# A change to a kernel

A Trainium2 kernel in Tile for eight cores. Each change is traced through the code before it is run; then its result is given, and at the end why.

## The kernel

This version passes the check below. Lines that stand in the diff are not repeated here, as marked.

~~~python
# ... lines 1 to 6 stand in the diff
OP = mybir.AluOpType
AX = mybir.AxisListType
P = 128
D = 256
H = 16
HD = 16
NB = 2
def input_shard_spec():
    return {
        "x": (("core_a", "core_b", "hbm"), None, None),
        "ctx_1024": (("core_a", "core_b", "hbm"), None, None),
    }
def kernel(tc, ins, outs):
    nc = tc.nc
# ... lines 21 to 398 stand in the diff
~~~

## The check

Each version is built for the chip and then run in the instruction-level simulator with its race detector on. The run must end, and the outputs must be finite and agree with the reference within bounds. A version can fail by a data race, a semaphore race, a deadlock, NaN or inf, wrong values, a read of memory that it has not written, or a refusal by the build. The simulator fills memory that was never written with NaN and refuses most reads of bytes that still belong to an earlier tile. Tile gives a tile its slot at its first write; tiles of one tag take their slots in the order in which the code first writes them, while other ready work may be reordered; a deadlock over slots is found when the kernel is built. The race detector takes semaphore waits and drains, with what follows from them, as order. Queue order serves between TensorE's matmuls and transposes, except in the row-tile case below; on another engine it does not order a compute instruction's write after an earlier compute instruction's read, whatever the distance. It also counts as data races, when nothing orders them, two engines on one PSUM bank and 32-partition quadrant, reads included; two matmuls from different row tiles of one tiling mode into one bank and quadrant; and two Pool instructions in which different Q7 cores both read or both write the same 16 partitions, the cores being counted from each operand's start partition. A wait on an engine's compute instruction covers its earlier compute instructions. Most reads of SBUF or PSUM bytes last written under another tensor's name are refused, padding included.

## Change 1, to the kernel above

~~~diff
--- before.py
+++ after.py
@@ -1,6 +1,10 @@
 import concourse.bass as bass
 from concourse import mybir
-from concourse.kernels.custom_comms.mesh import tile_mesh_allgather_device
+from concourse.libnrt import (
+    PhysicalAddress,
+    get_dma_mask_from_physical,
+    logical_to_physical_core_id,
+)
 F32 = mybir.dt.float32
 BF = mybir.dt.bfloat16
 AF = mybir.ActivationFunctionType
@@ -21,378 +25,385 @@
     out = outs[0]
     nc.scalar.preload_act_table_set("natural_log_exp_and_others")
     with tc.sbuf_pool(name="const", bufs=1) as cp, tc.sbuf_pool(
-        name="work", bufs=2
-    ) as wp, tc.sbuf_pool(name="pp", bufs=6) as pp, tc.psum_pool(
+        name="work", bufs=4
+    ) as wp, tc.sbuf_pool(name="pp", bufs=8) as pp, tc.psum_pool(
         name="ps", bufs=2
     ) as ps, tc.psum_pool(name="po", bufs=2) as po, tc.psum_pool(name="pm", bufs=2) as pm:
-        x_sb = cp.tile([P, 4, D], BF, name="x_sb")
-        xv = ins["x"].rearrange("b (t p) d -> p (b t) d", p=P)
-        nc.sync.dma_start(out=x_sb[:, 0:2, :], in_=xv[:, 0:2, :])
-        w_qkv = cp.tile([P, 2, 288], BF, name="w_qkv")
-        nc.scalar.dma_start(
-            out=w_qkv[:], in_=ins["L0_attn_w_attn"].rearrange("(c p) n -> p c n", p=P)
-        )
-        nc.sync.dma_start(out=x_sb[:, 2:4, :], in_=xv[:, 2:4, :])
-        c_sb = cp.tile([P, 4, D], BF, name="c_sb")
-        cv = ins["ctx_1024"].rearrange("b (t p) d -> p (b t) d", p=P)
-        nc.scalar.dma_start(out=c_sb[:], in_=cv[:])
-        w_p1 = cp.tile([P, 2, D], BF, name="w_p1")
-        w_q2 = cp.tile([P, 2, D], BF, name="w_q2")
-        w_kv2 = cp.tile([P, 2, 2 * D], BF, name="w_kv2")
-        w_p2 = cp.tile([P, 2, D], BF, name="w_p2")
-        w_f = cp.tile([P, 2, D], BF, name="w_f")
-        for eng, t, nm in (
-            (nc.sync, w_kv2, "L0_xattn_Wkv"),
-            (nc.sync, w_p1, "L0_attn_w_proj"),
-            (nc.sync, w_q2, "L0_xattn_Wq"),
-            (nc.sync, w_p2, "L0_xattn_Wproj"),
-            (nc.sync, w_f, "L0_ffn_weights"),
-        ):
-            eng.dma_start(out=t[:], in_=ins[nm].rearrange("(c p) n -> p c n", p=P))
-        gq = cp.tile([P, 1], BF, name="gq")
-        gk = cp.tile([P, 1], BF, name="gk")
-        for t, nm in ((gq, "L0_xattn_q_gamma"), (gk, "L0_xattn_k_gamma")):
-            for j in range(8):
-                nc.gpsimd.dma_start(
-                    out=t[16 * j : 16 * j + 16, :],
-                    in_=ins[nm].rearrange("(d o) -> d o", o=1),
-                )
-        f_sc = cp.tile([P, 2], BF, name="f_sc")
-        nc.gpsimd.dma_start(
-            out=f_sc[:], in_=ins["L0_ffn_scale"].rearrange("(c p) -> p c", p=P),
-            allow_slow_non_contiguous=True,
-        )
-        f_b = cp.tile([1, D], BF, name="f_b")
-        nc.gpsimd.dma_start(out=f_b[:], in_=ins["L0_ffn_bias"].rearrange("(o d) -> o d", o=1))
-        ident = cp.tile([P, P], BF, name="ident")
-        nc.vector.memset(ident[:], 1.0)
-        nc.gpsimd.affine_select(
-            out=ident[:], in_=ident[:], pattern=[[-1, P]], compare_op=OP.is_equal,
-            fill=0.0, base=0, channel_multiplier=1,
-        )
-        blk8 = cp.tile([P, 8], F32, name="blk8")
-        nc.vector.memset(blk8[:], 1.0)
-        nc.gpsimd.affine_select(
-            out=blk8[:], in_=blk8[:], pattern=[[-16, 8]], compare_op=OP.is_ge,
-            fill=0.0, base=0, channel_multiplier=1,
-        )
-        nc.gpsimd.affine_select(
-            out=blk8[:], in_=blk8[:], pattern=[[16, 8]], compare_op=OP.is_ge,
-            fill=0.0, base=15, channel_multiplier=-1,
-        )
-        blkc = cp.tile([P, 2, H], BF, name="blkc")
-        nc.vector.memset(blkc[:], 0.0)
+        every = cp.tile([P, 8, 4, D], BF, name="every")
+        nc.vector.memset(every[:], 0.0)
+        with tc.collective(
+            replica_groups=[list(range(8))], shared_outs=[every[:]], sems=4
+        ) as cc:
+            body(tc, nc, ins, out, cc, every, cp, wp, pp, ps, po, pm)
+def body(tc, nc, ins, out, cc, every, cp, wp, pp, ps, po, pm):
+    x_sb = cp.tile([P, 4, D], BF, name="x_sb")
+    xv = ins["x"].rearrange("b (t p) d -> p (b t) d", p=P)
+    w_qkv = cp.tile([P, 2, 288], BF, name="w_qkv")
+    c_sb = cp.tile([P, 4, D], BF, name="c_sb")
+    cv = ins["ctx_1024"].rearrange("b (t p) d -> p (b t) d", p=P)
+    w_p1 = cp.tile([P, 2, D], BF, name="w_p1")
+    w_q2 = cp.tile([P, 2, D], BF, name="w_q2")
+    w_kv2 = cp.tile([P, 2, 2 * D], BF, name="w_kv2")
+    w_p2 = cp.tile([P, 2, D], BF, name="w_p2")
+    w_f = cp.tile([P, 2, D], BF, name="w_f")
+    g2 = cp.tile([1, 2, HD], BF, name="g2")
+    f_sc = cp.tile([1, D], BF, name="f_sc")
+    f_b = cp.tile([1, D], BF, name="f_b")
+    def wload(eng, t, nm):
+        eng.dma_start(out=t[:], in_=ins[nm].rearrange("(c p) n -> p c n", p=P))
+    def row(eng, dst, nm):
+        eng.dma_start(out=dst, in_=ins[nm].rearrange("(o d) -> o d", o=1))
+    nc.sync.dma_start(out=x_sb[:, 0:2, :], in_=xv[:, 0:2, :])
+    wload(nc.scalar, w_qkv, "L0_attn_w_attn")
+    nc.sync.dma_start(out=x_sb[:, 2:4, :], in_=xv[:, 2:4, :])
+    nc.scalar.dma_start(out=c_sb[:], in_=cv[:])
+    wload(nc.sync, w_kv2, "L0_xattn_Wkv")
+    row(nc.sync, g2[:, 0, :], "L0_xattn_q_gamma")
+    row(nc.scalar, g2[:, 1, :], "L0_xattn_k_gamma")
+    wload(nc.sync, w_p1, "L0_attn_w_proj")
+    wload(nc.sync, w_q2, "L0_xattn_Wq")
+    wload(nc.sync, w_f, "L0_ffn_weights")
+    wload(nc.sync, w_p2, "L0_xattn_Wproj")
+    row(nc.sync, f_sc[:], "L0_ffn_scale")
+    row(nc.sync, f_b[:], "L0_ffn_bias")
+    ident = cp.tile([P, P], BF, name="ident")
+    nc.gpsimd.memset(ident[:], 1.0)
+    nc.gpsimd.affine_select(
+        out=ident[:], in_=ident[:], pattern=[[-1, P]], compare_op=OP.is_equal,
+        fill=0.0, base=0, channel_multiplier=1,
+    )
+    blk8 = cp.tile([P, 8], F32, name="blk8")
+    nc.gpsimd.memset(blk8[:], 1.0)
+    nc.gpsimd.affine_select(
+        out=blk8[:], in_=blk8[:], pattern=[[-16, 8]], compare_op=OP.is_ge,
+        fill=0.0, base=0, channel_multiplier=1,
+    )
+    nc.gpsimd.affine_select(
+        out=blk8[:], in_=blk8[:], pattern=[[16, 8]], compare_op=OP.is_ge,
+        fill=0.0, base=15, channel_multiplier=-1,
+    )
+    meo = cp.tile([P, 2], F32, name="meo")
+    b8 = blk8[:].rearrange("p (j e) -> p e j", e=2)
+    nc.vector.tensor_reduce(out=meo[:], in_=b8, axis=AX.X, op=OP.add)
+    blkc = cp.tile([P, 2, H], BF, name="blkc")
+    nc.vector.memset(blkc[:], 0.0)
+    for c in range(2):
+        nc.vector.tensor_scalar(
+            out=blkc[:, c, 8 * c : 8 * c + 8], in0=blk8[:], scalar1=1.0 / HD,
+            scalar2=None, op0=OP.mult,
+        )
+    ones = cp.tile([1, P], BF, name="ones")
+    nc.vector.memset(ones[:], 1.0)
+    one32 = cp.tile([1, 1], F32, name="one32")
+    nc.vector.memset(one32[:], 1.0)
+    eps6 = cp.tile([P, 1], F32, name="eps6")
+    nc.vector.memset(eps6[:], 1e-6)
+    wk_rep = cp.tile([P, 2, P], BF, name="wk_rep")
+    for c in range(2):
+        nc.vector.tensor_copy(
+            out=wk_rep[:, c, :].rearrange("p (j d) -> p j d", d=HD),
+            in_=w_qkv[:, c, 256:272].unsqueeze(1).to_broadcast([P, 8, HD]),
+        )
+    def mm_tile():
+        return pm.tile([P, 512], F32, name="mm", tag="mm")
+    def mm_tile_bf():
+        return pm.tile([P, 1024], BF, name="mmb", tag="mm")
+    def transposed(srcs, dst, evac):
+        tp = mm_tile_bf()
+        n = len(srcs)
+        v = tp[:, 0 : 2 * n * P].rearrange("p (c n) -> p c n", c=2)
+        for t, src in enumerate(srcs):
+            for c in range(2):
+                nc.tensor.transpose(
+                    v[:, c, t * P : (t + 1) * P], src[:, c * P : (c + 1) * P], ident[:]
+                )
+        evac(out=dst, in_=v)
+    def proj_T(w, c0, srcT, n):
+        qp = mm_tile()
+        qv = qp[:, 0 : 2 * n].rearrange("p (c n) -> p c n", c=2)
+        for c in range(2):
+            for k in range(2):
+                nc.tensor.matmul(
+                    qv[:, c, :], lhsT=w[:, k, c0 + c * P : c0 + (c + 1) * P],
+                    rhs=srcT[:, k, :], start=(k == 0), stop=(k == 1),
+                )
+        return qv
+    qT1, ke1, ko1, v1 = {}, {}, {}, {}
+    def self_proj(b):
+        xT = cp.tile([P, 2, 256], BF, name=f"xT{b}")
+        transposed([x_sb[:, 2 * b + i, :] for i in range(2)], xT[:], nc.vector.tensor_copy)
+        kp = mm_tile()
+        for k in range(2):
+            nc.tensor.matmul(
+                kp[:, 0:256], lhsT=wk_rep[:, k, :], rhs=xT[:, k, :],
+                start=(k == 0), stop=(k == 1),
+            )
+        ke = cp.tile([P, 256], BF, name=f"ke1{b}")
+        ko = cp.tile([P, 256], BF, name=f"ko1{b}")
+        nc.vector.tensor_scalar(out=ke[:], in0=kp[:, 0:256], scalar1=meo[:, 0:1], scalar2=None, op0=OP.mult)
+        nc.vector.tensor_scalar(out=ko[:], in0=kp[:, 0:256], scalar1=meo[:, 1:2], scalar2=None, op0=OP.mult)
+        qv = proj_T(w_qkv, 0, xT, 256)
+        q = cp.tile([P, 2, 256], BF, name=f"qT1{b}")
+        nc.scalar.copy(out=q[:], in_=qv)
+        vp = mm_tile()
+        for tt in range(2):
+            for k in range(2):
+                nc.tensor.matmul(
+                    vp[:, tt * 16 : tt * 16 + 16], lhsT=xT[:, k, tt * P : (tt + 1) * P],
+                    rhs=w_qkv[:, k, 272:288], start=(k == 0), stop=(k == 1),
+                )
+        v = cp.tile([P, 2, 17], BF, name=f"v1{b}")
+        nc.gpsimd.memset(v[:], 1.0)
+        nc.vector.tensor_copy(
+            out=v[:, :, 0:16], in_=vp[:, 0:32].rearrange("p (t d) -> p t d", t=2)
+        )
+        qT1[b], ke1[b], ko1[b], v1[b] = q, ke, ko, v
+    def rms_rstd(srcT, nt, tag):
+        sq = wp.tile([P, 2, nt * P], BF, name="sq", tag="sq" + tag)
+        nc.gpsimd.tensor_tensor(out=sq[:], in0=srcT, in1=srcT, op=OP.mult)
+        sp = mm_tile()
+        for tt in range(nt):
+            for c in range(2):
+                nc.tensor.matmul(
+                    sp[:, tt * 16 : tt * 16 + 16], lhsT=sq[:, c, tt * P : (tt + 1) * P],
+                    rhs=blkc[:, c, :], start=(c == 0), stop=(c == 1),
+                )
+        lnv = wp.tile([P, nt * H], F32, name="lnv", tag="lnv" + tag)
+        nc.scalar.activation(out=lnv[:], in_=sp[:, 0 : nt * H], func=AF.Ln, bias=eps6[:])
+        rs = wp.tile([P, nt * H], BF, name="rs", tag="rs" + tag)
+        nc.scalar.activation(out=rs[:], in_=lnv[:], func=AF.Exp, scale=-0.5)
+        rx = wp.tile([P, nt, 2, P], BF, name="rx", tag="rx" + tag)
+        nc.gpsimd.tensor_copy(
+            out=rx[:].rearrange("p t c (h d) -> p (t c h) d", d=HD),
+            in_=rs[:].unsqueeze(2).to_broadcast([P, nt * H, HD]),
+        )
+        rp = mm_tile()
+        rv = rp[:, 0 : 2 * nt * P].rearrange("p (c n) -> p c n", c=2)
+        for tt in range(nt):
+            for c in range(2):
+                nc.tensor.matmul(
+                    rv[:, c, tt * P : (tt + 1) * P], lhsT=rx[:, tt, c, :], rhs=ident[:],
+                    start=True, stop=True,
+                )
+        return rv
+    gmeo = cp.tile([P, 2], F32, name="gmeo")
+    def gamma_prep():
+        grow = cp.tile([1, 8, HD], F32, name="grow")
+        gpr = cp.tile([1, HD], F32, name="gpr")
+        nc.vector.tensor_tensor(out=gpr[:], in0=g2[:, 0, :], in1=g2[:, 1, :], op=OP.mult)
+        nc.vector.tensor_copy(out=grow[:], in_=gpr[:].unsqueeze(1).to_broadcast([1, 8, HD]))
+        gp = mm_tile()
+        nc.tensor.matmul(
+            gp[:, 0:1], lhsT=grow[:].rearrange("o j d -> o (j d)"), rhs=one32[:],
+            start=True, stop=True,
+        )
+        gcol = cp.tile([P, 1], F32, name="gcol")
+        nc.vector.tensor_copy(out=gcol[:], in_=gp[:, 0:1])
+        nc.vector.tensor_scalar(
+            out=gmeo[:], in0=meo[:], scalar1=gcol[:], scalar2=None, op0=OP.mult
+        )
+    ke2, ko2, v2 = {}, {}, {}
+    def ctx_side(b):
+        cT = cp.tile([P, 2, 256], BF, name=f"cT{b}")
+        transposed([c_sb[:, 2 * b + i, :] for i in range(2)], cT[:], nc.vector.tensor_copy)
+        kv = proj_T(w_kv2, 0, cT, 256)
+        ksb = wp.tile([P, 2, 256], BF, name="ksb", tag="ksb")
+        nc.vector.tensor_copy(out=ksb[:], in_=kv)
+        rv = rms_rstd(ksb[:], 2, "k")
+        kh = wp.tile([P, 2, 256], BF, name="kh", tag="kh")
+        nc.vector.tensor_tensor(out=kh[:], in0=ksb[:], in1=rv, op=OP.mult)
+        ke = cp.tile([P, 2, 256], BF, name=f"ke2{b}")
+        ko = cp.tile([P, 2, 256], BF, name=f"ko2{b}")
+        nc.vector.tensor_scalar(out=ke[:], in0=kh[:], scalar1=gmeo[:, 0:1], scalar2=None, op0=OP.mult)
+        nc.vector.tensor_scalar(out=ko[:], in0=kh[:], scalar1=gmeo[:, 1:2], scalar2=None, op0=OP.mult)
+        v = cp.tile([P, 2, H, 17], BF, name=f"v2{b}")
+        nc.gpsimd.memset(v[:], 1.0)
+        vp = mm_tile()
+        for tt in range(2):
+            for k in range(2):
+                nc.tensor.matmul(
+                    vp[:, tt * 256 : tt * 256 + 256], lhsT=cT[:, k, tt * P : (tt + 1) * P],
+                    rhs=w_kv2[:, k, 256:512], start=(k == 0), stop=(k == 1),
+                )
+        nc.vector.tensor_copy(
+            out=v[:, :, :, 0:16], in_=vp[:].rearrange("p (t h d) -> p t h d", t=2, d=HD)
+        )
+        ke2[b], ko2[b], v2[b] = ke, ko, v
+    wfT = cp.tile([P, 2, D], BF, name="wfT")
+    def ffn_prep():
+        sp = mm_tile()
+        for c in range(2):
+            nc.tensor.matmul(
+                sp[:, c : c + 1], lhsT=f_sc[:, c * P : (c + 1) * P], rhs=ones[:, 0:1],
+                start=True, stop=True,
+            )
+        fsc32 = cp.tile([P, 2], F32, name="fsc32")
+        nc.vector.tensor_copy(out=fsc32[:], in_=sp[:, 0:2])
+        ws = cp.tile([P, 2, D], BF, name="ws")
+        nc.vector.tensor_scalar(
+            out=ws[:], in0=w_f[:], scalar1=0.0, scalar2=2.0, op0=OP.is_ge, op1=OP.mult
+        )
+        ws2 = cp.tile([P, 2, D], BF, name="ws2")
         for c in range(2):
             nc.vector.tensor_scalar(
-                out=blkc[:, c, 8 * c : 8 * c + 8], in0=blk8[:], scalar1=1.0 / HD,
-                scalar2=None, op0=OP.mult,
+                out=ws2[:, c, :], in0=ws[:, c, :], scalar1=1.0, scalar2=fsc32[:, c : c + 1],
+                op0=OP.subtract, op1=OP.mult,
             )
-        meo = cp.tile([P, 2], F32, name="meo")
-        b8 = blk8[:].rearrange("p (j e) -> p e j", e=2)
-        nc.vector.tensor_reduce(out=meo[:], in_=b8, axis=AX.X, op=OP.add)
-        gam = cp.tile([P, 1], F32, name="gam")
-        nc.vector.tensor_tensor(out=gam[:], in0=gq[:], in1=gk[:], op=OP.mult)
-        gmeo = cp.tile([P, 2], F32, name="gmeo")
+        transposed([ws2[:, 0, :], ws2[:, 1, :]], wfT[:], nc.vector.tensor_copy)
+    def ln_apply(r, dst):
+        st = wp.tile([P, 6], F32, name="st", tag="st")
+        nc.vector.bn_stats(out=st[:], in_=r)
+        mv = wp.tile([P, 2], F32, name="mv", tag="mv")
+        nc.vector.bn_aggr(out=mv[:], in_=st[:])
+        rstd = wp.tile([P, 1], F32, name="rstd", tag="rstd")
+        nc.gpsimd.tensor_scalar(
+            out=rstd[:], in0=mv[:, 1:2], scalar1=1e-5, scalar2=-0.5, op0=OP.add, op1=OP.pow
+        )
         nc.vector.tensor_scalar(
-            out=gmeo[:], in0=meo[:], scalar1=gam[:], scalar2=None, op0=OP.mult
-        )
-        ones = cp.tile([1, P], BF, name="ones")
-        nc.vector.memset(ones[:], 1.0)
-        eps5 = cp.tile([P, 1], F32, name="eps5")
-        nc.vector.memset(eps5[:], 1e-5)
-        eps6 = cp.tile([P, 1], F32, name="eps6")
-        nc.vector.memset(eps6[:], 1e-6)
-        wk_rep = cp.tile([P, 2, P], BF, name="wk_rep")
-        for c in range(2):
-            nc.vector.tensor_copy(
-                out=wk_rep[:, c, :].rearrange("p (j d) -> p j d", d=HD),
-                in_=w_qkv[:, c, 256:272].unsqueeze(1).to_broadcast([P, 8, HD]),
+            out=dst, in0=r, scalar1=mv[:, 0:1], scalar2=rstd[:], op0=OP.subtract, op1=OP.mult
+        )
+    x1 = [cp.tile([P, D], BF, name=f"x1_{t}") for t in range(4)]
+    x2 = [cp.tile([P, D], BF, name=f"x2_{t}") for t in range(4)]
+    out_sb = cp.tile([P, 4, D], BF, name="out_sb")
+    def finish(o, t, w_p, res, dst):
+        ov = o[:, 0 : H * 17].rearrange("p (h e) -> p h e", e=17)
+        linv = wp.tile([P, H], F32, name="linv", tag="linv")
+        nc.vector.reciprocal(out=linv[:], in_=ov[:, :, 16])
+        y = wp.tile([P, D], BF, name="y", tag="y")
+        nc.vector.tensor_tensor(
+            out=y[:].rearrange("p (h d) -> p h d", d=HD), in0=ov[:, :, 0:16],
+            in1=linv[:].unsqueeze(2).to_broadcast([P, H, HD]), op=OP.mult,
+        )
+        yT = wp.tile([P, 2, P], BF, name="yT", tag="yT")
+        transposed([y[:]], yT[:], nc.vector.tensor_copy)
+        pr = mm_tile()
+        nc.tensor.matmul(pr[:, 0:D], lhsT=ident[:], rhs=res, start=True, stop=False)
+        for k in range(2):
+            nc.tensor.matmul(
+                pr[:, 0:D], lhsT=yT[:, k, :], rhs=w_p[:, k, :], start=False, stop=(k == 1)
             )
-        def mm_tile():
-            return pm.tile([P, 512], F32, name="mm", tag="mm")
-        def mm_tile_bf():
-            return pm.tile([P, 1024], BF, name="mmb", tag="mm")
-        def transpose_tokens(src, dst, t0, nt, evac):
-            tp = mm_tile_bf()
-            v = tp[:, 0 : 2 * nt * P].rearrange("p (c n) -> p c n", c=2)
-            for t in range(nt):
+        ln_apply(pr[:, 0:D], dst)
+    def attention(qt, kts, q, ke, ko, vx, causal):
+        o = po.tile([P, 512], F32, name="o", tag="o")
+        n = 0
+        for kt in kts:
+            for g in range(2):
+                s = ps.tile([P, 2, 4, P], F32, name="s", tag="s")
                 for c in range(2):
-                    nc.tensor.transpose(
-                        v[:, c, t * P : (t + 1) * P],
-                        src(t0 + t)[:, c * P : (c + 1) * P],
-                        ident[:],
-                    )
-            evac(out=dst, in_=v)
-        xT, qT1, ke1, ko1, v1 = [], [], [], [], []
-        for b in range(NB):
-            t = cp.tile([P, 2, 256], BF, name=f"xT{b}")
-            transpose_tokens(
-                lambda i: x_sb[:, i, :], t[:], 2 * b, 2,
-                nc.vector.tensor_copy if b == 0 else nc.scalar.copy,
-            )
-            xT.append(t)
-            qp = mm_tile()
-            qv = qp[:].rearrange("p (c n) -> p c n", c=2)
-            for c in range(2):
-                for k in range(2):
-                    nc.tensor.matmul(
-                        qv[:, c, :], lhsT=w_qkv[:, k, c * P : (c + 1) * P], rhs=t[:, k, :],
-                        start=(k == 0), stop=(k == 1),
-                    )
-            q = cp.tile([P, 2, 256], BF, name=f"qT1{b}")
-            nc.scalar.copy(out=q[:], in_=qv)
-            qT1.append(q)
-            kp = mm_tile()
-            for k in range(2):
-                nc.tensor.matmul(
-                    kp[:, 0:256], lhsT=wk_rep[:, k, :], rhs=t[:, k, :],
-                    start=(k == 0), stop=(k == 1),
-                )
-            ke = cp.tile([P, 256], BF, name=f"ke1{b}")
-            ko = cp.tile([P, 256], BF, name=f"ko1{b}")
-            nc.vector.tensor_scalar(out=ke[:], in0=kp[:, 0:256], scalar1=meo[:, 0:1], scalar2=None, op0=OP.mult)
-            nc.vector.tensor_scalar(out=ko[:], in0=kp[:, 0:256], scalar1=meo[:, 1:2], scalar2=None, op0=OP.mult)
-            ke1.append(ke)
-            ko1.append(ko)
-            vp = mm_tile()
-            for tt in range(2):
-                for k in range(2):
-                    nc.tensor.matmul(
-                        vp[:, tt * 16 : tt * 16 + 16], lhsT=t[:, k, tt * P : (tt + 1) * P],
-                        rhs=w_qkv[:, k, 272:288], start=(k == 0), stop=(k == 1),
-                    )
-            v = cp.tile([P, 2, 17], BF, name=f"v1{b}")
-            nc.vector.memset(v[:], 1.0)
-            nc.vector.tensor_copy(
-                out=v[:, :, 0:16], in_=vp[:, 0:32].rearrange("p (t d) -> p t d", t=2)
-            )
-            v1.append(v)
-        def rms_rstd(sb, srcT, sq_eng):
-            sq = wp.tile([P, 2, 256], BF, name="sq", tag="sq")
-            sq_eng.tensor_tensor(out=sq[:], in0=srcT, in1=srcT, op=OP.mult)
-            sp = mm_tile()
-            for tt in range(2):
-                for c in range(2):
-                    nc.tensor.matmul(
-                        sp[:, tt * 16 : tt * 16 + 16], lhsT=sq[:, c, tt * P : (tt + 1) * P],
-                        rhs=blkc[:, c, :], start=(c == 0), stop=(c == 1),
-                    )
-            lnv = wp.tile([P, 2 * H], F32, name="lnv", tag="lnv")
-            nc.scalar.activation(out=lnv[:], in_=sp[:, 0 : 2 * H], func=AF.Ln, bias=eps6[:])
-            rs = wp.tile([P, 2, H], BF, name="rs", tag="rs")
-            nc.scalar.activation(
-                out=rs[:].rearrange("p t h -> p (t h)"), in_=lnv[:], func=AF.Exp, scale=-0.5
-            )
-            rx = wp.tile([P, 2, 2, P], BF, name="rx", tag="rx")
-            nc.gpsimd.tensor_copy(
-                out=rx[:].rearrange("p t c (h d) -> p (t c h) d", d=HD),
-                in_=rs[:].rearrange("p t h -> p (t h)").unsqueeze(2).to_broadcast([P, 2 * H, HD]),
-            )
-            rp = mm_tile()
-            rv = rp[:].rearrange("p (c n) -> p c n", c=2)
-            for tt in range(2):
-                for c in range(2):
-                    nc.tensor.matmul(
-                        rv[:, c, tt * P : (tt + 1) * P], lhsT=rx[:, tt, c, :], rhs=ident[:],
-                        start=True, stop=True,
-                    )
-            return rv
-        def proj_T(w, c0, srcT):
-            qp = mm_tile()
-            qv = qp[:].rearrange("p (c n) -> p c n", c=2)
-            for c in range(2):
-                for k in range(2):
-                    nc.tensor.matmul(
-                        qv[:, c, :], lhsT=w[:, k, c0 + c * P : c0 + (c + 1) * P],
-                        rhs=srcT[:, k, :], start=(k == 0), stop=(k == 1),
-                    )
-            return qv
-        ke2, ko2, v2 = [], [], []
-        def ctx_side(b):
-            cT = cp.tile([P, 2, 256], BF, name=f"cT{b}")
-            transpose_tokens(lambda i: c_sb[:, i, :], cT[:], 2 * b, 2, nc.vector.tensor_copy)
-            kv = proj_T(w_kv2, 0, cT)
-            ksb = wp.tile([P, 2, 256], BF, name="ksb", tag="ksb")
-            nc.vector.tensor_copy(out=ksb[:], in_=kv)
-            rv = rms_rstd(None, ksb[:], nc.gpsimd)
-            kh = wp.tile([P, 2, 256], BF, name="kh", tag="kh")
-            nc.vector.tensor_tensor(out=kh[:], in0=ksb[:], in1=rv, op=OP.mult)
-            ke = cp.tile([P, 2, 256], BF, name=f"ke2{b}")
-            ko = cp.tile([P, 2, 256], BF, name=f"ko2{b}")
-            nc.vector.tensor_scalar(out=ke[:], in0=kh[:], scalar1=gmeo[:, 0:1], scalar2=None, op0=OP.mult)
-            nc.vector.tensor_scalar(out=ko[:], in0=kh[:], scalar1=gmeo[:, 1:2], scalar2=None, op0=OP.mult)
-            ke2.append(ke)
-            ko2.append(ko)
-            v = cp.tile([P, 2, H, 17], BF, name=f"v2{b}")
-            nc.gpsimd.memset(v[:], 1.0)
-            for tt in range(2):
-                vp = mm_tile()
-                for k in range(2):
-                    nc.tensor.matmul(
-                        vp[:, 0:256], lhsT=cT[:, k, tt * P : (tt + 1) * P],
-                        rhs=w_kv2[:, k, 256:512], start=(k == 0), stop=(k == 1),
-                    )
-                nc.vector.tensor_copy(
-                    out=v[:, tt, :, 0:16],
-                    in_=vp[:, 0:256].rearrange("p (h d) -> p h d", d=HD),
-                )
-            v2.append(v)
-        def ln_apply(r, dst):
-            st = wp.tile([P, 6], F32, name="st", tag="st")
-            nc.vector.bn_stats(out=st[:], in_=r[:])
-            mv = wp.tile([P, 2], F32, name="mv", tag="mv")
-            nc.vector.bn_aggr(out=mv[:], in_=st[:])
-            lv = wp.tile([P, 1], F32, name="lv", tag="lv")
-            nc.scalar.activation(out=lv[:], in_=mv[:, 1:2], func=AF.Ln, bias=eps5[:])
-            rstd = wp.tile([P, 1], F32, name="rstd", tag="rstd")
-            nc.scalar.activation(out=rstd[:], in_=lv[:], func=AF.Exp, scale=-0.5)
-            nmr = wp.tile([P, 1], F32, name="nmr", tag="nmr")
-            nc.vector.scalar_tensor_tensor(
-                out=nmr[:], in0=mv[:, 0:1], scalar=-1.0, in1=rstd[:], op0=OP.mult, op1=OP.mult
-            )
-            nc.gpsimd.tensor_scalar(
-                out=dst, in0=r[:], scalar1=rstd[:], scalar2=nmr[:], op0=OP.mult, op1=OP.add
-            )
-        linv_all = cp.tile([P, 4, H], F32, name="linv_all")
-        def finish_unit(o, t, w_p, res, dst, keep):
-            ov = o[:, 0 : H * 17].rearrange("p (h e) -> p h e", e=17)
-            if keep:
-                linv = linv_all[:, t, :]
-            else:
-                lt = wp.tile([P, H], F32, name="linv", tag="linv")
-                linv = lt[:]
-            nc.vector.reciprocal(out=linv, in_=ov[:, :, 16])
-            y = wp.tile([P, D], BF, name="y", tag="y")
-            nc.vector.tensor_tensor(
-                out=y[:].rearrange("p (h d) -> p h d", d=HD), in0=ov[:, :, 0:16],
-                in1=linv.unsqueeze(2).to_broadcast([P, H, HD]), op=OP.mult,
-            )
-            yT = wp.tile([P, 2, P], BF, name="yT", tag="yT")
-            transpose_tokens(lambda i: y[:], yT[:], 0, 1, nc.vector.tensor_copy)
-            pr = mm_tile()
-            for k in range(2):
-                nc.tensor.matmul(
-                    pr[:, 0:D], lhsT=yT[:, k, :], rhs=w_p[:, k, :], start=(k == 0), stop=(k == 1)
-                )
-            r = wp.tile([P, D], F32, name="r", tag="r")
-            nc.vector.tensor_tensor(out=r[:], in0=pr[:, 0:D], in1=res, op=OP.add)
-            ln_apply(r, dst)
-        def attention(b, qT, ke, ko, vx, causal, done):
-            o = [po.tile([P, 512], F32, name=f"o{qt}", tag=f"o{qt}", bufs=1) for qt in range(2)]
-            first = [True, True]
-            for kt in range(2):
-                q0 = 128 if (causal and kt == 1) else 0
-                nq = 256 - q0
-                for hq in range(4):
-                    c, j0 = hq // 2, 2 * (hq % 2)
-                    s = ps.tile([P, 2, 512], F32, name="s", tag="s")
                     for e in range(2):
                         for jj in range(2):
-                            j = j0 + jj
-                            kk = (ke, ko)[e](c)
+                            rows = slice(64 * g + 32 * jj, 64 * g + 32 * jj + 32)
                             nc.tensor.matmul(
-                                s[:, jj, e * nq : (e + 1) * nq],
-                                lhsT=kk[32 * j : 32 * j + 32, kt * P : (kt + 1) * P],
-                                rhs=qT[32 * j : 32 * j + 32, c, q0:256],
-                                start=True, stop=True, tile_position=(32 * j, 0),
+                                s[:, jj, 2 * c + e, :],
+                                lhsT=(ke, ko)[e](c)[rows, kt * P : (kt + 1) * P],
+                                rhs=q(c, rows), start=True, stop=True,
+                                tile_position=(rows.start, 0),
                             )
-                    p = pp.tile([P, 4, 256], BF, name="p", tag="p")
-                    nc.scalar.activation(
-                        out=p[:, :, 0:nq].rearrange("p (j e) n -> p j (e n)", j=2)
-                        if nq == 256
-                        else p[:].rearrange("p a n -> p (a n)")[:, 0 : 4 * nq].rearrange("p (j n) -> p j n", j=2),
-                        in_=s[:, :, 0 : 2 * nq], func=AF.Exp, scale=0.25,
+                p = pp.tile([P, 2, 4, P], BF, name="p", tag="p")
+                nc.scalar.activation(out=p[:], in_=s[:], func=AF.Exp, scale=0.25)
+                if causal and kt == qt:
+                    pv = p[:].rearrange("p j a n -> p (j a) n")
+                    nc.gpsimd.affine_select(
+                        out=pv, in_=pv, pattern=[[0, 8], [1, P]],
+                        compare_op=OP.is_ge, fill=0.0, base=0, channel_multiplier=-1,
                     )
-                    pf = p[:].rearrange("p a n -> p (a n)")[:, 0 : 4 * nq].rearrange("p (a n) -> p a n", a=4)
-                    if causal:
-                        nc.gpsimd.affine_select(
-                            out=pf[:, :, 0:128], in_=pf[:, :, 0:128], pattern=[[0, 4], [1, 128]],
-                            compare_op=OP.is_ge, fill=0.0, base=0, channel_multiplier=-1,
-                        )
-                    for a in range(4):
-                        h = 4 * hq + a
-                        for qt in range(q0 // 128, 2):
-                            lastk = 0 if (causal and qt == 0) else 1
+                for jj in range(2):
+                    for c in range(2):
+                        for e in range(2):
+                            h = 8 * c + 2 * (2 * g + jj) + e
                             nc.tensor.matmul(
-                                o[qt][:, h * 17 : h * 17 + 17],
-                                lhsT=pf[:, a, qt * 128 - q0 : qt * 128 - q0 + 128],
-                                rhs=vx(kt, h), start=first[qt],
-                                stop=(kt == lastk and h == H - 1), skip_group_check=True,
+                                o[:, h * 17 : h * 17 + 17], lhsT=p[:, jj, 2 * c + e, :],
+                                rhs=vx(kt, h), start=(n == 0),
+                                stop=(kt == kts[-1] and n >= 16 * (len(kts) - 1)),
+                                skip_group_check=True,
                             )
-                            first[qt] = False
-                if causal and kt == 0:
-                    done(0, o[0])
-                if kt == 1:
-                    if not causal:
-                        done(0, o[0])
-                    done(1, o[1])
-        x1 = [cp.tile([P, D], BF, name=f"x1_{t}") for t in range(4)]
-        x2 = [cp.tile([P, D], BF, name=f"x2_{t}") for t in range(4)]
-        out_sb = cp.tile([P, 4, D], BF, name="out_sb")
-        wfT = cp.tile([P, 2, D], BF, name="wfT")
-        def ffn_prep():
-            fsc32 = cp.tile([P, 2], F32, name="fsc32")
-            nc.vector.tensor_copy(out=fsc32[:], in_=f_sc[:])
-            ws = wp.tile([P, 2, D], BF, name="ws", tag="ws")
-            nc.gpsimd.tensor_scalar(
-                out=ws[:], in0=w_f[:], scalar1=0.0, scalar2=2.0, op0=OP.is_ge, op1=OP.mult
+                            n += 1
+        return o
+    def self_att(b, qt):
+        return attention(
+            qt, [0] if qt == 0 else [1, 0],
+            lambda c, rows: qT1[b][rows, c, qt * P : (qt + 1) * P],
+            lambda c: ke1[b], lambda c: ko1[b], lambda kt, h: v1[b][:, kt, :], True,
+        )
+    qh = {}
+    def x_prep(t):
+        x1T = wp.tile([P, 2, P], BF, name="x1T", tag="x1T")
+        transposed([x1[t][:]], x1T[:], nc.vector.tensor_copy)
+        qv = proj_T(w_q2, 0, x1T, P)
+        qsb = wp.tile([P, 2, P], BF, name="qsb", tag="qsb")
+        nc.vector.tensor_copy(out=qsb[:], in_=qv)
+        rv = rms_rstd(qsb[:], 1, "q")
+        q = cp.tile([P, 2, P], BF, name=f"qh{t}")
+        nc.vector.tensor_tensor(out=q[:], in0=qsb[:], in1=rv, op=OP.mult)
+        qh[t] = q
+    def cross_att(b, qt):
+        t = 2 * b + qt
+        return attention(
+            qt, [0, 1], lambda c, rows: qh[t][rows, c, :],
+            lambda c: ke2[b][:, c, :], lambda c: ko2[b][:, c, :],
+            lambda kt, h: v2[b][:, kt, h, :], False,
+        )
+    def ffn(t):
+        x2T = wp.tile([P, 2, P], BF, name="x2T", tag="x2T")
+        transposed([x2[t][:]], x2T[:], nc.vector.tensor_copy)
+        yp = mm_tile()
+        nc.tensor.matmul(yp[:, 0:D], lhsT=ones[:], rhs=f_b[:], start=True, stop=False)
+        for k in range(2):
+            nc.tensor.matmul(
+                yp[:, 0:D], lhsT=x2T[:, k, :], rhs=wfT[:, k, :], start=False, stop=(k == 1)
             )
-            ws2 = wp.tile([P, 2, D], BF, name="ws2", tag="ws2")
-            for c in range(2):
-                nc.gpsimd.tensor_scalar(
-                    out=ws2[:, c, :], in0=ws[:, c, :], scalar1=1.0, scalar2=fsc32[:, c : c + 1],
-                    op0=OP.subtract, op1=OP.mult,
-                )
-            transpose_tokens(lambda i: ws2[:, i, :], wfT[:], 0, 2, nc.vector.tensor_copy)
-        def ffn(t):
-            x2T = wp.tile([P, 2, P], BF, name="x2T", tag="x2T")
-            transpose_tokens(lambda i: x2[i][:], x2T[:], t, 1, nc.vector.tensor_copy)
-            yp = mm_tile()
-            for k in range(2):
-                nc.tensor.matmul(
-                    yp[:, 0:D], lhsT=x2T[:, k, :], rhs=wfT[:, k, :], start=(k == 0), stop=False
-                )
-            nc.tensor.matmul(yp[:, 0:D], lhsT=ones[:], rhs=f_b[:], start=False, stop=True)
-            z = wp.tile([P, D], BF, name="z", tag="z")
-            nc.vector.tensor_scalar(
-                out=z[:], in0=yp[:, 0:D], scalar1=100.0, scalar2=-100.0, op0=OP.min, op1=OP.max
-            )
-            r = wp.tile([P, D], F32, name="r", tag="r")
-            nc.vector.tensor_tensor(out=r[:], in0=z[:], in1=x2[t][:], op=OP.add)
-            ln_apply(r, out_sb[:, t, :])
-        for b in range(NB):
-            attention(
-                b, qT1[b], lambda c, b=b: ke1[b], lambda c, b=b: ko1[b],
-                lambda kt, h, b=b: v1[b][:, kt, :], True,
-                lambda qt, o, b=b: finish_unit(
-                    o, 2 * b + qt, w_p1, x_sb[:, 2 * b + qt, :], x1[2 * b + qt][:], True
-                ),
-            )
-            ctx_side(b)
-        ffn_prep()
-        for b in range(NB):
-            x1T = cp.tile([P, 2, 256], BF, name=f"x1T{b}")
-            transpose_tokens(lambda i: x1[i][:], x1T[:], 2 * b, 2, nc.vector.tensor_copy)
-            qv = proj_T(w_q2, 0, x1T)
-            qsb = wp.tile([P, 2, 256], BF, name="qsb", tag="qsb")
-            nc.vector.tensor_copy(out=qsb[:], in_=qv)
-            rv = rms_rstd(None, qsb[:], nc.gpsimd)
-            qh = cp.tile([P, 2, 256], BF, name=f"qh{b}")
-            nc.vector.tensor_tensor(out=qh[:], in0=qsb[:], in1=rv, op=OP.mult)
-            def done(qt, o, b=b):
-                t = 2 * b + qt
-                finish_unit(o, t, w_p2, x1[t][:], x2[t][:], False)
-                ffn(t)
-            attention(
-                b, qh, lambda c, b=b: ke2[b][:, c, :], lambda c, b=b: ko2[b][:, c, :],
-                lambda kt, h, b=b: v2[b][:, kt, h, :], False, done,
-            )
-        every = cp.tile([P, 8, 4 * D], BF, name="every")
-        tile_mesh_allgather_device(
-            tc, every[:], out_sb[:].rearrange("p t d -> p (t d)"), "R p f -> S p R f",
-            replica_groups=[list(range(8))],
-        )
-        ov = out.rearrange("(r b) (t p) d -> p r (b t) d", r=8, p=P)
-        ev = every[:].rearrange("p r (t d) -> p r t d", d=D)
-        for r in range(8):
-            (nc.sync if r % 2 == 0 else nc.scalar).dma_start(out=ov[:, r, :, :], in_=ev[:, r, :, :])
+        z = wp.tile([P, D], BF, name="z", tag="z")
+        nc.vector.tensor_scalar(
+            out=z[:], in0=yp[:, 0:D], scalar1=100.0, scalar2=-100.0, op0=OP.min, op1=OP.max
+        )
+        r = wp.tile([P, D], F32, name="r", tag="r")
+        nc.vector.tensor_tensor(out=r[:], in0=z[:], in1=x2[t][:], op=OP.add)
+        ln_apply(r[:], out_sb[:, t, :])
+    ov = out.rearrange("(r b) (t p) d -> p r (b t) d", r=8, p=P)
+    def send(t):
+        for arm in tc.SwitchCoreId([mybir.EngineType.Pool], n=256):
+            rank = arm.logical % 8
+            node = arm.node_id_4
+            phys0 = logical_to_physical_core_id(arm.logical - rank, node, trn_type="TRN2")
+            pa = PhysicalAddress.from_phys(phys0, node_id=node)
+            if rank == 0:
+                n = 0
+                for r in range(1, 8):
+                    ps_ = logical_to_physical_core_id(arm.logical + r, node, trn_type="TRN2")
+                    n += bin(get_dma_mask_from_physical(ps_, phys0)).count("1")
+                cc.wait_inc(cc.sems[t], n, acquire=[every[:, :, t, :]])
+            else:
+                mask = get_dma_mask_from_physical(int(arm) % 128, phys0)
+                cc.remote_dma(
+                    every[:, rank, t, :], out_sb[:, t, :], remote_sem=cc.sems[t],
+                    pid=pa.pnc, routing_id=pa.rid, dma_engine_mask=mask,
+                )
+        nc.sync.dma_start(out=ov[:, 0, t, :], in_=out_sb[:, t, :])
+        nc.sync.dma_start(out=ov[:, 1:8, t, :], in_=every[:, 1:8, t, :])
+    def fin1(b, qt, o):
+        t = 2 * b + qt
+        finish(o, t, w_p1, x_sb[:, t, :], x1[t][:])
+        x_prep(t)
+    def fin2(b, qt, o):
+        t = 2 * b + qt
+        finish(o, t, w_p2, x1[t][:], x2[t][:])
+        ffn(t)
+    self_proj(0)
+    o00 = self_att(0, 0)
+    o01 = self_att(0, 1)
+    fin1(0, 0, o00)
+    self_proj(1)
+    fin1(0, 1, o01)
+    gamma_prep()
+    ctx_side(0)
+    o10 = self_att(1, 0)
+    fin1(1, 0, o10)
+    o11 = self_att(1, 1)
+    fin1(1, 1, o11)
+    ctx_side(1)
+    ffn_prep()
+    for t in range(4):
+        b, qt = t // 2, t % 2
+        o = cross_att(b, qt)
+        fin2(b, qt, o)
+        send(t)
~~~

### Trace

1. The diff, hunk by hunk.
- Imports: the mesh allgather leaves; `PhysicalAddress`, `get_dma_mask_from_physical` and `logical_to_physical_core_id` come in.
- Pools: `work` has 4 bufs, `pp` 8; `s`, `o` and `mm` have 2 each. `every` is now [128, 8, 4, 256] BF, zeroed, and shared through `tc.collective(..., sems=4)`.
- Loads: `g2`, `f_sc`, `f_b` become one-partition rows on HWDGE queues.
- Constants: several memsets move to Pool; `one32` is new; `eps5` goes.
- Helpers: `transposed`, `proj_T` with a width, `rms_rstd` with `nt`, `gamma_prep`, `ffn_prep`, `ln_apply` with `pow`, `finish` with the residual added by TensorE.
- `attention` now works per query tile: one `s` of two banks, one `o`, a new head order.
- `send(t)`: remote DMA into rank 0, a wait on `cc.sems[t]`, two output DMAs.
- A new order of calls at the end.

2. PSUM space. `s` is 2·4·128·4 = 4096 B, two banks, so two slots take four banks. `o` takes two and `mm` two. The total is eight banks of eight, which fits. In SBUF, `every` is 8·4·256·2 = 16384 B per partition, the same as before, and the other growth is a few KiB.

3. Do two row tiles write one bank? The destination is `s[:, jj, 2 * c + e, :]`. Each `jj` covers 4·128·4 = 2048 B, exactly one bank. For g = 0, rows 0:32 write the first bank and rows 32:64 the second. For g = 1, rows 64:96 and 96:128 write the two banks of the next slot. Each call uses an even number of `s` tiles, 2 or 4, and a slot is reused only after the Exp that reads it. No bank receives concurrent writes from two row tiles. All eight [jj, 2c+e] blocks are written before Exp reads the whole tile.

4. Head indices. `rows` starts at 32·(2g+jj), so j = 2g+jj, and `h = 8 * c + 2 * (2 * g + jj) + e`. For g=1, jj=1, c=1, e=1 this is 8+6+1 = 15; the first is 0. `meo` masks the even or odd 16-row half of each 32-row block, so `ke` picks head 2j and `ko` head 2j+1. The mapping agrees.

5. Accumulation in `o`. The only `start` is at n = 0, on columns 0:17. By the Trainium skill's PSUM page, first_mm clears the whole bank's bits over the written quadrants. Later heads of the first kt find clear bits and overwrite; the second kt finds set bits and adds. With kts = [1, 0], n runs 0..31: n = 0 starts and n = 16..31 carry stop. With kts = [0], n = 0 carries both start and stop, and n = 1..15 still overwrite. Stop changes no bits by that page, and `skip_group_check=True` is kept. Is the last read column written? 15·17+17 = 272 = H·17, so yes.

6. Causal mask. For kt == qt the pattern [[0, 8], [1, P]] with channel multiplier −1 keeps query ≥ key over eight blocks. For qt = 1, kt = 0 needs no mask; for qt = 0, kt = 1 is omitted. Correct.

7. Small rows. Could a HWDGE load need a cast? The previous tiles `gq`, `f_sc`, `f_b` were BF on GpSimd, which may cast, so a float32 source would be refused now. The input dtype is not printed. However, `x` and most of the weights already go through sync into BF, and the old code widened BF `f_sc` into `fsc32`, which would be pointless with a float32 source. This is a small residual risk. `grow` repeats the product eight times; the K=1 matmul by `one32` puts element j·16+d on partition 16j+d. `sp[:, c]` likewise equals scale[c·128+p]. Both operands of each matmul share one dtype.

8. LayerNorm. `pr` gets `ident.T @ res` with start, then two projection products without start, so it is residual plus projection. `bn_stats` and the final `tensor_scalar` read one PSUM tensor each, on VectorE. The Pool op reads only `mv` and writes `rstd`, both in SBUF, so Pool touches no PSUM. (var + 1e-5)^-0.5 is the same function as Ln/Exp. The Trainium skill does not say whether Pool has `pow`; nothing printed excludes it. Both pointer scalars are F32.

9. Can `mm`, with two slots, deadlock? In `finish` the order is `tp`, then `pr`. `pr` may be opened early by the ident product, but it then waits for `yT`, which needs only `tp`, already opened. `tp` is freed by its copy. `ffn` has the same shape with `yp`. In `ctx_side` the order is tp, kv, sp, rp, vp; each is consumed before a second later tile is needed. For `o`: o00 and o01 hold both slots, and o10 waits for `fin1(0, 0)` to read o00, which is earlier in the code. No cycle.

10. Two accumulation groups in one bank: `proj_T` completes c=0 (k=0,1) before c=1 starts, so the second first_mm clears only bits of a finished group. `vp` with tt and `sp` with tt do the same. The transposes accumulate nothing.

11. Quadrants and Pool: all Pool operands start at partition 0, so the same core owns the same partitions in consecutive operations. VectorE pairs such as `z` and `x2[t]` both start at partition 0. `kh` and `y` each have one PSUM tensor and one SBUF tensor.

12. `send`. On ranks 1 to 7, `cc.remote_dma(every[:, rank, t, :], out_sb[:, t, :], remote_sem=cc.sems[t], ...)` targets rank 0. On rank 0, n sums the set bits of seven masks, and `wait_inc` acquires `every[:, :, t, :]`. Can a later t meet an earlier wait? Each t has its own semaphore, and the wait needs every increment of all seven senders. Counts agree if `int(arm) % 128` and `logical_to_physical_core_id(arm.logical + r, ...)` name the same core; the library is not printed. Only rank 0 waits for these counts, so there is no ring of waits on them. Different t and rank name disjoint slices.

13. Is the memset of `every` ordered before remote writes? It precedes the collective's entry, and `every[:]` is declared in `shared_outs`. The ready exchange lies in the library, not shown. The sync DMA reading `every[:, 1:8, t, :]` follows the acquire of these bytes. `out_sb[:, t, :]` is written by `ln_apply` before `send(t)`, and slot 0 of the output comes from `out_sb`.

14. What do the other ranks store? They never receive, so `ov[:, 1:8, t, :]` there is zeros and `ov[:, 0, ...]` is their own part. Rank 0's output is complete. If every core's output were compared, seven would be wrong. The printed check does not say which core's output is taken. The zero fill keeps the other ranks' reads defined, so no NaN arises.

15. Weighing. The arithmetic, bank use, slot order and local dependencies close. Two things stay open: which ranks are compared (wrong values if all) and the library's mask count (a hang if `n` is more than the increments that arrive). The riskiest new access is the read of `every[:, 1:8, t, :]`, closed on rank 0 by `cc.wait_inc(cc.sems[t], n, acquire=[every[:, :, t, :]])` and elsewhere by the memset. The forecast is a pass, with wrong values on ranks other than 0 as the main alternative.

Verdict before the run: it passes the check (chance of passing: 70 in 100).

### Result

The version was refused by the build.

~~~text
AssertionError: tensor_scalar on nc.gpsimd: op0=add and op1=pow must each be one of bypass, add, subtract, mult, max, min, is_equal, is_gt, is_ge, is_le, is_lt, the Pool engine's TENSOR_SCALAR op set (neuron-cc: NCC_IXCG966 "Instruction engine check failed (Pool)"; a bit-vector op pair is a Vector-engine-only form there, NCC_IBIR766). not_equal and the bit-vector ops run on nc.vector.tensor_scalar; divide, pow, mod and abs_max on neither engine's tensor_scalar
~~~

## Trying a fix

The message refuses a `tensor_scalar` on `nc.gpsimd` with op0=add and op1=pow: pow is outside Pool's listed set, and the last sentence excludes it on the Vector engine's `tensor_scalar` too. The one printed place is in `ln_apply`, where `rstd` is computed from `mv[:, 1:2]` with `scalar1=1e-5, scalar2=-0.5`. The change put this line in place of two ScalarE activations, Ln with bias `eps5` and Exp with scale -0.5, and dropped `eps5`. Moving the op to VectorE would be refused as well. A repair has to supply (var + 1e-5)^-0.5 from allowed functions: exp(-0.5·ln(var + 1e-5)) does, from the table set already preloaded, here with a [P, 1] tile holding 1e-5 as the bias, as before the change. The other printed `tensor_scalar` calls run on VectorE and use mult, is_ge, subtract, min and max only.

~~~diff
--- before.py
+++ after.py
@@ -99,4 +99,6 @@
     eps6 = cp.tile([P, 1], F32, name="eps6")
     nc.vector.memset(eps6[:], 1e-6)
+    eps5 = cp.tile([P, 1], F32, name="eps5")
+    nc.vector.memset(eps5[:], 1e-5)
     wk_rep = cp.tile([P, 2, P], BF, name="wk_rep")
     for c in range(2):
@@ -257,7 +259,7 @@
         nc.vector.bn_aggr(out=mv[:], in_=st[:])
         rstd = wp.tile([P, 1], F32, name="rstd", tag="rstd")
-        nc.gpsimd.tensor_scalar(
-            out=rstd[:], in0=mv[:, 1:2], scalar1=1e-5, scalar2=-0.5, op0=OP.add, op1=OP.pow
-        )
+        lv = wp.tile([P, 1], F32, name="lv", tag="lv")
+        nc.scalar.activation(out=lv[:], in_=mv[:, 1:2], func=AF.Ln, bias=eps5[:])
+        nc.scalar.activation(out=rstd[:], in_=lv[:], func=AF.Exp, scale=-0.5)
         nc.vector.tensor_scalar(
             out=dst, in0=r, scalar1=mv[:, 0:1], scalar2=rstd[:], op0=OP.subtract, op1=OP.mult
~~~

Both activations stood in the passing version with the same operands, so the refused pair of ops is gone and no new kind of instruction enters. `lv` and `eps5` add a few bytes per partition; `lv` is written and read in a straight chain, so its four slots cannot form a cycle. The larger risk is what the refusal hid: the remote increments counted by `n`, the ready exchange before the first send, and which ranks' outputs are compared. Chance of passing: 62 in 100.

The patched version was refused by the build.

~~~text
ValueError: After the barrier signal I-116 (kernel.py:34), a core can reach the end of the program without waiting for the barrier (by arm 4 of any switch_core_id). On that path, issue one of the tc.collective's transfers or signals, or call its wait_entry_barrier.
~~~

### A second try, on top of the first

The first fault is gone: the build no longer names `pow`, and another one that it hid now shows. Entering `tc.collective` at line 34 makes each core signal a barrier, and every path must later wait for it. In `send`, the arms of ranks 1 to 7 issue `cc.remote_dma`, which the message accepts. The arm of rank 0 holds only `cc.wait_inc`, which declares the expected count and executes nothing, so that path ends without the barrier wait. Arm 4 is likely a physical core number that maps to rank 0. The change brought the fault in by replacing the allgather, in which all cores sent, with sends from seven ranks. The repair has to supply the wait on rank 0's path; its arm in the first `send` is the narrowest place, with `every`, the shared buffer, named as what the wait synchronizes.

~~~diff
--- before.py
+++ after.py
@@ -374,4 +374,6 @@
                     ps_ = logical_to_physical_core_id(arm.logical + r, node, trn_type="TRN2")
                     n += bin(get_dma_mask_from_physical(ps_, phys0)).count("1")
+                if t == 0:
+                    cc.wait_entry_barrier(synchronizes=[every[:]])
                 cc.wait_inc(cc.sems[t], n, acquire=[every[:, :, t, :]])
             else:
~~~

In the first switch every arm now either transfers or waits for the barrier, so no core reaches the end without it. All eight cores signal at entry, before any wait, so no cycle of cores arises. The new risk is what `synchronizes` takes, since its meaning is not printed. Behind it remain the count `n` against what each masked DMA adds, and the zeros that ranks 1 to 7 store in `out`, which would fail if their outputs are compared. Chance of passing: 50 in 100.

The patched version passed the check.

The pass confirms that the rebuilt `ln_apply` and one barrier wait on rank 0 satisfy the build and simulator; the patched version was not run on a chip. It cures both faults and gives up the single Pool instruction for `rstd`. What `synchronizes` orders is not shown. "in which all cores sent" guesses at the inside of the allgather, which is not printed.

## Why change 1 failed

The first rule comes from the first message: each op of a `tensor_scalar` must be in its engine's set. The second comes from the build's barrier message: after the barrier signal, each path through a core's program must wait for the barrier, by a transfer or signal of the collective or by an explicit wait, and an announced count is neither. Before the change, `AF.Ln` and `AF.Exp` on ScalarE gave the root, and the exchange was left to `tile_mesh_allgather_device`, which likely made the barrier wait itself.

On a chip. The build refuses this version, so no program exists and nothing reaches a chip.

The trace in hindsight. Step 8 went wrong. It reached the exact line, wrote "nothing printed excludes it", and closed on that absence. In the kernel before the change, the Pool `tensor_scalar` calls used is_ge, mult, subtract and add, so `pow` was a new op in that form with no support on the page. That called for an open risk of refusal, and step 15 did not list one.

Step 2 put the other SBUF growth at a few KiB. Four slots per `work` tag in place of two, with two more `p` tiles of 2048 B, come to more than 20 KiB per partition; that still fits and decides nothing here.

Step 12 took `cc.wait_inc` for a wait in itself. By default it only announces that the semaphore will gain the count, and what waits is the later store that reads `every[:, 1:8, t, :]`. The conclusion, no ring of waits, stands, but the same slip hid the second fault: the rank 0 arm held nothing that waits for the entry barrier.

Step 13 passed that barrier to "The ready exchange lies in the library". The transfers of ranks 1 to 7 were enough for their paths; rank 0 issues none, and the build refused its path until the patched version called `cc.wait_entry_barrier` there.

Step 14 offered wrong values on the other ranks, and steps 12 and 15 left the mask count open. The patched version leaves both as they were and passes, so neither was a fault under this check.

To carry over. When a change puts a computation into an engine's `tensor_scalar`, check each of `op0` and `op1` against that engine's op set; an op such as `pow` that the passing code never used in that form stays an open build risk until something supports it. In a collective written by hand, check also that every path through a core's program waits for the entry barrier, by a transfer or signal of the collective or by an explicit wait; the path of a rank which only receives needs the explicit wait unless it issues a signal.
